# A change to a kernel

A Trainium2 kernel in raw Bass. Each change is traced through the code before it is run; then its result is given, and at the end why.

## The inputs

From the reference program:

~~~python
kernel_name = 'mk_macaron_d1_jaxref_r8_ad4abf'
_drawn_inputs = setup_inputs
def setup_inputs(seed: int=0):
    np.random.seed(seed)
    _w = jnp.asarray
    def _L0_attn_setup():
        import jax, jax.numpy as jnp
        import numpy as np
        B, N, D = (4, 512, 128)
        EPS = 1e-05
        key = jax.random.key(seed)
        kx, kq, kk, kv, ka, kg, ko = jax.random.split(key, 7)
        s = D ** (-0.5)
        return {'x': jax.random.normal(kx, (B, N, D), dtype=jnp.float32), 'gamma': jnp.ones((D,), dtype=jnp.float32), 'wq': jax.random.normal(kq, (D, D), dtype=jnp.float32) * s, 'wk': jax.random.normal(kk, (D, D), dtype=jnp.float32) * s, 'wv': jax.random.normal(kv, (D, D), dtype=jnp.float32) * s, 'wa': jax.random.normal(ka, (D, 2 * D), dtype=jnp.float32) * s, 'wg': jax.random.normal(kg, (D, D), dtype=jnp.float32) * s, 'wo': jax.random.normal(ko, (D, D), dtype=jnp.float32) * s}
    _L0_attn_in = _L0_attn_setup()
    def _L0_ffn_setup():
        import jax, jax.numpy as jnp
        import numpy as np
        B, S, D, E, H = (2, 128, 128, 16, 256)
        TOP_K = 2
        TEMP = 1.0
        key = jax.random.key(seed)
        ks = jax.random.split(key, 4)
        sc_d = 1.0 / np.sqrt(D)
        sc_h = 1.0 / np.sqrt(H)
        return {'x': jax.random.normal(ks[0], (B, S, D), dtype=jnp.float32), 'Wr': jax.random.normal(ks[1], (D, E), dtype=jnp.float32) * sc_d, 'br': jnp.zeros((E,), dtype=jnp.float32), 'W1': jax.random.normal(ks[2], (E, D, H), dtype=jnp.float32) * sc_d, 'b1': jnp.zeros((E, H), dtype=jnp.float32), 'W2': jax.random.normal(ks[3], (E, H, D), dtype=jnp.float32) * sc_h, 'b2': jnp.zeros((E, D), dtype=jnp.float32)}
    _L0_ffn_in = _L0_ffn_setup()
    _d = {'L0_attn_x': _L0_attn_in['x'], 'L0_attn_gamma': _L0_attn_in['gamma'], 'L0_attn_wq': _L0_attn_in['wq'], 'L0_attn_wk': _L0_attn_in['wk'], 'L0_attn_wv': _L0_attn_in['wv'], 'L0_attn_wa': _L0_attn_in['wa'], 'L0_attn_wg': _L0_attn_in['wg'], 'L0_attn_wo': _L0_attn_in['wo'], 'L0_ffn_Wr': _L0_ffn_in['Wr'], 'L0_ffn_br': _L0_ffn_in['br'], 'L0_ffn_W1': _L0_ffn_in['W1'], 'L0_ffn_b1': _L0_ffn_in['b1'], 'L0_ffn_W2': _L0_ffn_in['W2'], 'L0_ffn_b2': _L0_ffn_in['b2']}
    _x0 = _d['L0_attn_x']
    _d['L0_attn_x'] = jax.random.normal(jax.random.fold_in(jax.random.key(seed), 1), (32, 256, 128), dtype=_x0.dtype)
    del _x0
    return _d
def setup_inputs(seed=0):
    import zlib
    import numpy as np
    out = dict(_drawn_inputs(seed))
    spreads = {'L0_attn_gamma': (1.0, 0.2),
     'L0_ffn_br': (0.0, 0.1),
     'L0_ffn_b1': (0.0, 0.1),
     'L0_ffn_b2': (0.0, 0.1)}
    factors = {}
    for name, (base, spread) in spreads.items():
        noise = np.random.default_rng([zlib.crc32(name.encode()), seed]).standard_normal(out[name].shape)
        drawn = base * np.exp(spread * noise) if base else spread * noise
        out[name] = jnp.asarray(drawn.astype(out[name].dtype))
    for name, factor in factors.items():
        out[name] = (out[name] * factor).astype(out[name].dtype)
    return out
~~~

## The kernel

This version passes the check below. Parts that the changes do not touch are left out, as marked.

~~~python
import concourse.bass as bass
from concourse import mybir
from contextlib import ExitStack
P = 128
D = 128
B, N = 32, 256
E, H = 16, 256
G = 4
T = B * N // G // P
C = N // T
BG = B // G
NT = 2 * T + E
NP = NT // 2
SLOTS = 4
XBUF = 3
XBUFS = 4
LIFT = 1.0 / D
ZEROS = 4
EPS = 1e-5
TINY = 1e-18
PI = 3.141592653589793
ROOT2 = 2.0 ** 0.5
ROUND = 12582912.0
ORDER = [("N", (0, 0), None), ("N", (0, 1), None), ("R", 0, 0), ("L", 0, 1), ("P", 0, 0, 0), ("P", 0, 1, 0),
         ("G", 0, 0, 0, 4), ("L", 1, 2), ("K", 0, 0, 0), ("L", 2, 4), ("L", 4, 5), ("W", 0, 0), ("N", (0, 2), None),
         ("B0", 0, 0), ("R", 0, 1), ("P", 0, 2, 0), ("L", 5, 6), ("B", 0, 0, 0), ("K", 0, 1, 0), ("L", 6, 8),
         ("W", 0, 1), ("B", 0, 0, 1), ("B0", 0, 1), ("R", 0, 2), ("E", 0, 0, 0, 0, 24), ("G", 0, 1, 0, 4),
         ("K", 0, 2, 0), ("C", 0, 0, 0, 4), ("P", 0, 3, 0), ("E", 0, 1, 0, 0, 24), ("S", 0), ("N", None, 0),
         ("B", 0, 1, 0), ("G", 0, 2, 0, 3), ("G", 0, 2, 3, 4), ("P", 1, 0, 0), ("W", 0, 2), ("T", 0), ("B", 0, 1, 1),
         ("B0", 0, 2), ("A0", 0), ("N", (0, 3), None), ("A", 0), ("I", 0), ("G", 0, 3, 0, 2), ("H", 0),
         ("B", 0, 2, 0), ("A1", 0), ("G", 0, 3, 2, 3), ("G", 0, 3, 3, 4), ("R", 0, 3), ("C", 0, 1, 0, 1), ("J", 0),
         ("E", 0, 2, 0, 0, 8), ("AP", 0), ("K", 0, 3, 0), ("U", 0), ("A2", 0), ("C", 0, 1, 1, 4), ("P", 1, 1, 0),
         ("E", 0, 2, 0, 8, 24), ("G", 1, 0, 0, 4), ("S", 1), ("N", None, 1), ("A3", 0), ("T", 1),
         ("W", 0, 3), ("B", 0, 2, 1), ("B0", 0, 3), ("A0", 1), ("N", (1, 0), None), ("A", 1), ("I", 1),
         ("H", 1), ("B", 0, 3, 0), ("B", 0, 3, 1), ("A1", 1), ("R", 1, 0), ("J", 1), ("AP", 1), ("C", 0, 2, 0, 2),
         ("E", 0, 3, 0, 0, 8), ("K", 1, 0, 0), ("U", 1), ("A2", 1), ("C", 0, 2, 2, 4), ("E", 0, 3, 0, 8, 24),
         ("W", 1, 0), ("S", 2), ("N", None, 2), ("A3", 1), ("T", 2), ("B0", 1, 0),
# ... lines 38 to 50 left out
HALVED = ((1, 3),)
PAIRS_BY = {
# ... lines 53 to 75 left out
PRODUCTS_BY = {
# ... lines 77 to 79 left out
               ("P", 0, 2, 0): (0, 0, 0, 0, 0, 0, 0, 0, 0, 0, 0, 0, 0, 0, 0, 0, 2, 3, 4, 6, 7, 8, 10, 11, 12, 14, 15, 16, 18, 19, 20, 20),
               ("G", 0, 1, 0, 4): (20, 20, 20, 20, 20, 20, 20, 20, 20, 20, 20, 20, 20, 20, 20, 20, 20, 20, 20, 20, 20, 20, 20, 20, 20, 20, 20, 20, 20, 20, 20, 20),
               ("P", 0, 3, 0): (20, 20, 20, 20, 20, 20, 20, 20, 20, 20, 20, 20, 20, 20, 20, 20, 20, 20, 20, 20, 20, 20, 21, 23, 24, 26, 27, 29, 30, 32, 33, 34),
               ("G", 0, 2, 0, 3): (36, 38, 39, 41, 42, 44, 44, 44, 44, 44, 44, 44, 44, 44, 44, 44, 44, 44, 44, 44, 44, 44, 44, 44),
               ("G", 0, 2, 3, 4): (44, 44, 44, 44, 44, 44, 44, 44),
               ("P", 1, 0, 0): (44, 44, 44, 44, 44, 44, 44, 44, 44, 44, 44, 44, 44, 44, 44, 44, 44, 44, 44, 44, 44, 44, 44, 44, 44, 44, 44, 44, 44, 44, 46, 47),
               ("G", 0, 3, 0, 2): (49, 50, 52, 53, 55, 56, 58, 59, 61, 62, 63, 65, 66, 68, 68, 68),
               ("G", 0, 3, 2, 3): (68, 68, 68, 68, 68, 68, 68, 68), ("G", 0, 3, 3, 4): (68, 68, 68, 68, 68, 68, 68, 68),
               ("P", 1, 1, 0): (68, 68, 68, 68, 68, 68, 68, 68, 68, 68, 68, 68, 68, 68, 68, 68, 68, 68, 68, 68, 68, 68, 68, 68, 68, 68, 68, 68, 68, 68, 70, 71),
               ("G", 1, 0, 0, 4): (73, 74, 76, 77, 79, 80, 82, 83, 85, 86, 88, 89, 91, 92, 92, 92, 92, 92, 92, 92, 92, 92, 92, 92, 92, 92, 92, 92, 92, 92, 92, 92),
               ("P", 1, 2, 0): (92, 92, 92, 92, 92, 92, 92, 92, 92, 92, 92, 92, 92, 92, 92, 92, 92, 92, 92, 92, 92, 92, 92, 92, 92, 92, 92, 92, 92, 92, 92, 92),
               ("G", 1, 1, 0, 1): (92, 92, 92, 92, 92, 92, 92, 92), ("G", 1, 1, 1, 2): (92, 92, 92, 92, 92, 92, 92, 92),
               ("G", 1, 1, 2, 3): (92, 92, 92, 92, 92, 92, 92, 92), ("G", 1, 1, 3, 4): (92, 92, 92, 92, 92, 92, 92, 92),
               ("P", 1, 3, 0): (92, 92, 92, 92, 92, 92, 92, 92, 92, 92, 92, 92, 92, 92, 92, 92, 92, 92, 92, 92, 92, 92, 92, 92),
               ("P", 1, 3, 1): (92, 92, 92, 92, 92, 92, 92, 92),
               ("G", 1, 2, 0, 4): (92, 92, 92, 92, 92, 92, 92, 92, 92, 92, 92, 92, 92, 92, 92, 92, 92, 92, 92, 92, 92, 92, 92, 92, 92, 92, 92, 92, 92, 92, 92, 92),
               ("G", 1, 3, 0, 3): (92, 92, 92, 92, 92, 92, 92, 92, 92, 92, 92, 92, 92, 92, 92, 92, 92, 92, 92, 92, 92, 92, 92, 92),
               ("G", 1, 3, 3, 4): (92, 92, 92, 92, 92, 92, 92, 92)}
SLOT = {(f, g, 0): g for f in range(2) for g in range(G)}
SLOT.update({(f, g, 1): (g + 1) % G for f, g in HALVED})
TILES = {(f, g, h): (T * 3 // 4, T // 4)[h] if (f, g) in HALVED else T for f, g, h in SLOT}
def build(nc, x, gamma, wq, wk, wv, wa, wg, wo, wr, br, w1, b1, w2, b2, out):
    f32, bf16, i32, u32 = mybir.dt.float32, mybir.dt.bfloat16, mybir.dt.int32, mybir.dt.uint32
    ALU = mybir.AluOpType
    ACT = mybir.ActivationFunctionType
    AX = mybir.AxisListType
    ds = bass.ds
    add, sub, mult = ALU.add, ALU.subtract, ALU.mult
    x_v = x.rearrange("(g b) (c l) d -> g (b c) l d", g=G, l=T)
    out_v = out.rearrange("(g b) (c l) d -> g (b c) l d", g=G, l=T)
    rows_in = [nc.dram_tensor(f"rows_in{i}", (NT * P, D + 1), f32, kind="Internal").ap() for i in range(G)]
    rows_out = [nc.dram_tensor(f"rows_out{i}", (NT * P, D), f32, kind="Internal").ap() for i in range(G)]
    up_weights = nc.dram_tensor("up_weights", (E, D, H), f32, kind="Internal").ap()
    kind_no = {}
    turned = {}
    biases = {}
    routes, projected, pairs_before = {}, {}, {}
    psum_before = {}
    pairs_by = {}
    pairs_at = {}
    ranks_by = {}
    gathers = []
    seen, last, pairs = {}, None, 0
    for st in ORDER:
        if st[0] == "E":
            pairs_at[st] = pairs
            pairs += st[5] - st[4]
            pairs_by[st[1:4]] = pairs
# ... lines 128 to 138 left out
        if st[0] in ("R", "T", "A", "E", "A3"):
            last = st
    def rows_put(f, g, half):
        if half == 1:
            return XBUF + HALVED.index((f, g)), 16 * TILES[f, g, 1]
        rn = kind_no[("R", f, g)]
        return rn % XBUF, 16 * sum(TILES[st[1], st[2], 0] for st in kind_no if st[0] == "R"
                                       and kind_no[st] <= rn and kind_no[st] % XBUF == rn % XBUF)
    with ExitStack() as ctx:
        def sb(name, shape, dt):
            return ctx.enter_context(nc.sbuf_tensor(name, shape, dt))
        def sem(name):
            return ctx.enter_context(nc.semaphore(name))
        X = sb("X", [P, G, T, D], f32)
        XL = sb("XL", [P, XBUF, T, D + 1], f32)
        WUP = sb("WUP", [P, SLOTS, 2, H], f32)
        W2 = sb("W2", [P, E * H], f32)
        B2 = sb("B2", [P, 2, 4 * D], f32)
        CT = sb("CT", [P, 2 * P], f32)
        WA = sb("WA", [P, 6, D], f32)
        WO = sb("WO", [P, D], f32)
        WR = sb("WR", [P, E], f32)
        BR = sb("BR", [P, E], f32)
        GM = sb("GM", [P, 1], f32)
        GS = sb("GS", [P, 1], f32)
        ident = sb("ident", [P, P], f32)
        onesf = sb("onesf", [P, E], f32)
        before = sb("before", [P, P], bf16)
# ... lines 167 to 169 left out
        IDX = sb("IDX", [P, G, T, 2], u32)
        WGT = sb("WGT", [P, G, 2, T], f32)
        TE2 = sb("TE2", [1, G, NP], i32)
        TE4 = sb("TE4", [1, G, NP // 2], i32)
        stats = sb("stats", [P, 2 * T, 6], f32)
        steps = sb("steps", [P, 3, 2 * T], f32)
        rs = sb("rs", [P, 2 * T], f32)
        nb = sb("nb", [P, 2 * T], f32)
        XT = sb("XT", [P, T * D], f32)
# ... lines 179 to 184 left out
        nte = sb("nte", [P, E], f32)
        cum = sb("cum", [P, E], f32)
        basee = sb("basee", [P, E], f32)
        rowf = sb("rowf", [P, T, 2], f32)
        xs = sb("xs", [P, XBUFS, 4, D + 1], f32)
        xsT = sb("xsT", [P, 2, 2 * P], f32)
        hidT = sb("hidT", [P, 2, 4 * P], f32)
        eo = sb("eo", [P, 2, 4, D], f32)
        got = sb("got", [P, 2, T, D], f32)
        kv = sb("kv", [P, T * P], f32)
        cr = sb("cr", [P, T * P], f32)
        ci = sb("ci", [P, T * P], f32)
        qg = sb("qg", [P, T * P], f32)
        S = sb("S", [P, 4 * T * P], f32)
        marks = sb("marks", [P, 2, T, E + 1], f32)
        W = T * P
        tmp = [S[:, i * W:(i + 1) * W] for i in range(4)]
        XN = cr[:].rearrange("p (l d) -> p l d", l=T)
        def by_time(buf):
            return buf.rearrange("p (c l) -> p l c", l=T)
        zeros = kv[:]
        iota_i = S[:, 0:NT].bitcast(i32)
        ones_sq = S[:, 1024:1024 + P]
        rowsT = [hidT[:, 0, :], hidT[:, 1, :], xsT[:].rearrange("p v n -> p (v n)"), hidT[:, 0, :]]
        raw_up = S[:, 2 * W:4 * W]
        raw_bias, bias_rest = got[0:E, 0, 0:2, :].rearrange("e a d -> e (a d)"), got[0:E, 0, 2:4, :].rearrange("e a d -> e (a d)")
        bias_parts = got[0:E, 0, 4:7, :].rearrange("e a d -> e (a d)").bitcast(bf16).rearrange("e (a h) -> e a h", a=3)
        bias_rows = cr[0:3, :].bitcast(bf16)
        comb = ranks[:, 0:T * E]
        LG = ranks[:, 0:T * E].rearrange("p (t e) -> p t e", t=T)
        MX = ranks[:, T * E:T * E + T * 8].rearrange("p (t m) -> p t m", t=T)
        nth = ranks[:, 2 * T * E:2 * T * E + T * (E + 1)]
        hot = marks[:, :, :, 0:E]
        m2, df = ranks[:, T * E:T * E + 2 * T], ranks[:, T * E + 2 * T:T * E + 4 * T]
        sel = ranks[:, 0:2 * T * E].rearrange("p (k t e) -> p k t e", k=2, t=T)
        pos = ranks[:, 2 * T * E:3 * T * E].rearrange("p (t e) -> p t e", t=T)
        tcmp = ranks[0:1, 0:NT * E].rearrange("p (t e) -> p t e", t=NT)
        var, vh, na = steps[:, 0, :], steps[:, 1, :], steps[:, 2, :]
# ... lines 223 to 226 left out
        ps = [ctx.enter_context(nc.psum_tensor(f"bank{i}", [P, 512], f32)) for i in range(8)]
# ... lines 228 to 251 left out
        combined = sem("combined")
        xn_ready, xnT_ps, xnT_sb = sem("xn_ready"), sem("xnT_ps"), sem("xnT_sb")
        proj_ps, proj_act, proj_dve = sem("proj_ps"), sem("proj_act"), sem("proj_dve")
        r2_ready, r_ready, log_ready, inv_ready = sem("r2_ready"), sem("r_ready"), sem("log_ready"), sem("inv_ready")
# ... lines 256 to 261 left out
        def _(sp):
            sp.dma_start(X[:, 0, :, :], x_v[0]).then_inc(x_in[0], 16)
            sp.dma_start(raw_bias, b1).then_inc(up_bias_in, 16)
            sp.dma_start(WR[:], wr).then_inc(w_in, 16)
            sp.dma_start(BR[:], br.partition_broadcast(P)).then_inc(w_in, 16)
            sp.dma_start(GM[:], gamma.rearrange("(d o) -> d o", o=1)).then_inc(w_in, 16)
            sp.dma_start(X[:, 1, :, :], x_v[1]).then_inc(x_in[1], 16)
            sp.dma_start(raw_up.rearrange("d (e h) -> d e h", e=E), w1.rearrange("e d h -> d e h")).then_inc(raw_in, 16)
            def clear(g):
                share = NT * (D + 1) // ZEROS
                for i in range(ZEROS):
                    sp.dma_start(rows_in[g].rearrange("(p t) d -> p (t d)", p=P)[:, i * share:(i + 1) * share],
                                 zeros[:, 0:share]).then_inc(zeroed[g], 16)
# ... lines 275 to 277 left out
            for part in range(3):
                sp.dma_start(bias_rows[part:part + 1, :].rearrange("o (e h) -> o e h", e=E),
                             bias_parts[:, part, :]).then_inc(up_bias_put, 16)
            sp.dma_start(X[:, 2, :, :], x_v[2]).then_inc(x_in[2], 16)
            for c in range(2):
                sp.dma_start(W2[:].rearrange("h (e c o) -> h e c o", e=E, c=2)[:, :, c, :],
# ... lines 284 to 289 left out
            sp.dma_start(WA[:, 4:6, :], wa.rearrange("d (a c) -> d a c", a=2)).then_inc(wa_in, 16)
            sp.dma_start(WO[:], wo).then_inc(wa_in, 16)
            clear(1)
            sp.dma_start(X[:, 3, :, :], x_v[3]).then_inc(x_in[3], 16)
            clear(2)
            clear(3)
# ... lines 296 to 299 left out
            sp.wait_ge(up_put, up_parts)
            def experts(at, f, g, half, lo, hi):
                slot, loads = SLOT[f, g, half], (hi - lo) // 2
                def load_weights(d, v, old=True):
                    words = sp.value_load(TE4[0:1, slot, ds(d + lo // 2, 1)], min_val=0, max_val=E ** 4 - 1)
                    for h in range(2):
                        u = 2 * v + h
                        if old:
                            sp.wait_ge(hid_sb, at + (h - 3) + d * 2)
                        for a in range(2):
                            e = (words // E ** (2 * h + a)) % E if 2 * h + a < 3 else words // E ** 3
                            sp.dma_start(WUP[:, u, a, :],
                                         up_weights[ds(e, 1), :, :].rearrange("o d h -> (o d) h")).then_inc(up_in[u], 16)
                def rows(d, v, old):
                    if old:
                        sp.wait_ge(eo_sb, at - 6 + d * 2)
                    sp.dma_start(xs[:, v, :, :],
                                 rows_in[slot][ds((d + lo // 2) * 4 * P, 4 * P), :].rearrange("(q p) d -> p q d", p=P)).then_inc(xs_in[v], 16)
                def buf(d):
                    return (at // 2 + d) % XBUFS
                def step(d):
                    if d + 1 < loads:
                        rows(d + 1, buf(d + 1), at > 0 or d + 1 >= XBUFS)
                    load_weights(d, d % 2, at > 0 or d >= 2)
                sp.wait_ge(experts_ready, kind_no[("K", f, g, half)] + 1)
                load_weights(0, 0, at > 0)
                which, count = rows_put(f, g, half)
                sp.wait_ge(scattered[which], count)
                rows(0, buf(0), at > 0)
                for d in range(1, min(4, loads)):
                    if d == 1:
                        rows(1, buf(1), at > 0)
                    step(d)
                turns = max(0, loads - 5) // 4
                if turns:
                    with sp.Fori(0, turns) as q:
                        for d in range(4, 8):
                            rows(q * 4 + d + 1, buf(d + 1), True)
                            load_weights(q * 4 + d, d % 2)
                for d in range(4 + 4 * turns, loads):
                    step(d)
            waiting = []
            for st in ORDER:
                if st[0] == "E":
                    experts(pairs_at[st], *st[1:])
                    for cn, g in waiting:
                        sp.wait_ge(combined, 4 * (cn + 1))
                        sp.dma_start(out_v[g], X[:, g, :, :]).then_inc(stored, 16)
                    waiting = []
                if st[0] == "C" and st[1] == 1 and st[4] == 4:
                    waiting.append((gathers.index(st[1:3]), st[2]))
            for cn, g in waiting:
                for i in range(4):
                    sp.wait_ge(combined, 4 * cn + i + 1)
                    quarter = slice(i * T // 4, (i + 1) * T // 4)
                    sp.dma_start(out_v[g][:, quarter, :], X[:, g, quarter, :]).then_inc(stored, 16)
            sp.wait_ge(stored, 16 * (G + 3 * len(waiting)))
            for u in range(2):
                sp.wait_ge(eo_out[u], 16 * (pairs // SLOTS))
        @block.gpsimd
        def _(pool):
            chain = [0]
            def link(ins):
                chain[0] += 1
                ins.then_inc(pool_chain, 1)
                pool.wait_ge(pool_chain, chain[0])
# ... lines 366 to 375 left out
            link(pool.memset(keep[:], 1.0))
            pool.memset(keep[:, :, 0:1], 0.0)
            pool.memset(marks[:], 0.0)
            pool.tensor_copy(iota_f[:], iota_i).then_inc(consts, 1)
            pool.memset(B2[:], 0.0).then_inc(bias_clear, 1)
            pool.wait_ge(up_bias_in, 16)
            link(pool.tensor_copy(bias_parts[:, 0, :], raw_bias))
            link(pool.tensor_tensor(bias_rest, raw_bias, bias_parts[:, 0, :], sub))
            link(pool.tensor_copy(bias_parts[:, 1, :], bias_rest))
            pool.tensor_tensor(bias_parts[:, 2, :], bias_rest, bias_parts[:, 1, :], sub).then_inc(up_bias_split, 1)
            waited = [0, 0]
            def keep_behind(st, i):
                if i % 1 == 0 and PAIRS_BY[st][i // 1] > waited[0]:
                    waited[0] = PAIRS_BY[st][i // 1]
                    pool.wait_ge(eo_sb, waited[0])
                if i % 1 == 0 and PRODUCTS_BY[st][i // 1] > waited[1]:
                    waited[1] = PRODUCTS_BY[st][i // 1]
                    pool.wait_ge(proj_ps, waited[1])
            def scatter(n, m, f, g, half):
                slot, tiles = SLOT[f, g, half], TILES[f, g, half]
                b, (which, _) = kind_no[("R", f, g)] % XBUF, rows_put(f, g, half)
                first = T - tiles if half else 0
                parts = [range(first, first + tiles // 2), range(first + tiles // 2, first + tiles)]
                pool.wait_ge(rows_ready, n + 1)
                pool.wait_ge(zeroed[slot], 16 * ZEROS)
                for i, part in enumerate(parts):
                    for j in part:
                        keep_behind(("P", f, g, half), j - first)
                        pool.indirect_dma_start(rows_in[slot], bass.IndirectOffsetOnAxis(IDX[:, g, j, 0:1], 0),
                                                XL[:, b, j, :], None).then_inc(first_put[i], 16)
                for i, part in enumerate(parts):
                    pool.wait_ge(first_put[i], 8 * sum(TILES[st[1:]] for st in kind_no if st[0] == "P" and kind_no[st] <= m))
                    mine = slice(part[0], part[-1] + 1)
                    link(pool.tensor_copy(XL[:, b, mine, D:D + 1], WGT[:, g, 1, mine].unsqueeze(2)))
                    for j in part:
                        keep_behind(("P", f, g, half), tiles + j - first)
                        pool.indirect_dma_start(rows_in[slot], bass.IndirectOffsetOnAxis(IDX[:, g, j, 1:2], 0),
                                                XL[:, b, j, :], None).then_inc(scattered[which], 16)
            def gather(n, f, g, lo, hi):
                half = lo * T // 4 // TILES[f, g, 0]
                rows = (2 * TILES[f, g, half] + E - 1) * P
                for u in range(2):
                    pool.wait_ge(eo_out[u], 16 * (pairs_by[f, g, half] // SLOTS))
                for j in range(lo * T // 4, hi * T // 4):
                    if n > 0 and j % 4 == 0:
                        pool.wait_ge(combined, (n - 1) * 4 + j // 4 + 1)
                    for k in range(2):
                        keep_behind(("G", f, g, lo, hi), 2 * j - lo * T // 2 + k)
                        pool.indirect_dma_start(got[:, k, j, :], None, rows_out[SLOT[f, g, half]][0:rows, :],
                                                bass.IndirectOffsetOnAxis(IDX[:, g, j, k:k + 1], 0)).then_inc(got_in[j // 4], 16)
            for st in ORDER:
                if st[0] == "P":
                    scatter(kind_no[("K",) + st[1:]], kind_no[st], *st[1:])
                if st[0] == "G":
                    gather(gathers.index(st[1:3]), *st[1:])
        @block.scalar
        def _(act):
            def normalize(normed, g):
                act.wait_ge(norm_ready, normed)
                for j in range(T // 2, T):
                    ins = act.activation(XN[:, j, :], X[:, g, j, :], ACT.Identity,
                                         scale=rs[:, T + j:T + j + 1], bias=nb[:, T + j:T + j + 1])
                    if j % 4 == 3:
                        ins.then_inc(xn_ready_act, 1)
            def route(n):
                for i in range(4):
                    act.wait_ge(xt_ps, 4 * n + i + 1)
                    if i == 3:
                        act.wait_ge(first_logits, n + 1)
                    act.activation(rowsT[i], ps[i][:], ACT.Copy).then_inc(xt_sb, 1)
            def weigh(n):
                act.wait_ge(gap_ready, n + 1)
                act.activation(gexp[:], gap[:], ACT.Exp).then_inc(gap_exp, 1)
            def turn_comb(n):
                if n > 0:
                    act.wait_ge(bias_ps, 4 * n)
                act.wait_ge(ct_ps, n + 1)
                act.activation(CT[:], ps[4][:, 0:2 * P], ACT.Copy).then_inc(ct_sb, 1)
            def experts(at, f, g, half, lo, hi):
                pairs = hi - lo
                def tiles_of(m, static):
                    return 1 if static and m + lo == TILES[f, g, half] + E // 2 - 1 else 2
                def gelu(m, v, tiles):
                    act.wait_ge(hid_ps, at + m + 1)
                    act.activation(hidT[:, v, 0:tiles * 2 * P], ps[2 + v][:, 0:tiles * 2 * P], ACT.Gelu).then_inc(hid_sb, 1)
                def move_eo(m, u, buf, tiles, q=None):
                    act.wait_ge(eo_ps, at + m + 1)
                    if q is not None and u % 2 == 0:
                        act.wait_ge(eo_out[u // 2], 16 * (at // SLOTS + q))
                    for a in range(tiles):
                        t = u % 2 * 2 + a
                        ins = act.activation(eo[:, u // 2, t, :], ps[6 + u % 2][:, a * D:(a + 1) * D], ACT.Copy,
                                             scale=xs[:, buf, t, D:D + 1])
                    ins.then_inc(eo_sb, 1)
                def store(m, u, tiles=4):
                    act.wait_ge(eo_sb, at + m + 2)
                    act.dma_start(rows_out[SLOT[f, g, half]][ds((m + lo) * 2 * P, tiles * P), :].rearrange("(q p) d -> p q d", p=P),
                                  eo[:, u // 2, 0:tiles, :]).then_inc(eo_out[u // 2], 16)
                def move_xsT(m, v, tiles=2):
                    act.wait_ge(xsT_ps, at + m + 1)
                    act.activation(xsT[:, v, 0:tiles * P], ps[v][:, 0:tiles * P], ACT.Copy).then_inc(xsT_sb, 1)
                def step(m, u, q, static):
                    w = u % SLOTS
                    if not static or m < pairs:
                        gelu(m, u % 2, tiles_of(m, static))
                    if u % 2 == 1 and (not static or m >= 3):
                        store(m - 3, (u - 3) % SLOTS)
                    if not static or m + 2 < pairs:
                        move_xsT(m + 2, u % 2, tiles_of(m + 2, static))
                    if not static or m >= 1:
                        late = q + (w - 1) // SLOTS
                        move_eo(m - 1, (u - 1) % SLOTS, (at + u - 1) // 2 % XBUFS, tiles_of(m - 1, static), late if not static or late + at > 0 else None)
                move_xsT(0, 0)
                move_xsT(1, 1)
                first = min(pairs, SLOTS if at else 2 * SLOTS)
                turns = max(0, pairs - SLOTS - first) // (2 * SLOTS)
                for m in range(first):
                    step(m, m, m // SLOTS, True)
                if turns:
                    with act.Fori(0, turns) as q:
                        for u in range(first, first + 2 * SLOTS):
                            step(q * 2 * SLOTS + u, u, q * 2 + u // SLOTS, False)
                for m in range(first + turns * 2 * SLOTS, pairs + 1):
                    step(m, m, m // SLOTS, True)
                store(pairs - 2, (pairs - 2) % SLOTS, 2 + tiles_of(pairs - 1, True))
            def turn(n):
                for i in range(4):
                    act.wait_ge(xnT_ps, 4 * n + i + 1)
                    act.activation(by_time(XT[:])[:, 4 * i:4 * i + 4, :], ps[i][:].rearrange("p (l c) -> p l c", l=4), ACT.Copy,
                                   scale=GS[:, 0:1]).then_inc(xnT_sb, 1)
            def product(n, k):
                act.wait_ge(proj_ps, 24 * n + k + 1)
                return ps[turns_of[k % 6]][:]
            def attention(n):
                for blk in range(4):
                    cols = slice(blk * 512, (blk + 1) * 512)
                    for w, part in enumerate((cr, ci)):
                        there = product(n, 2 * blk + w)
                        act.activation(part[:, cols], there, ACT.Copy)
                        act.activation(tmp[w][:, cols], there, ACT.Square).then_inc(proj_act, 1)
                for blk in range(4):
                    there = product(n, 8 + 2 * blk)
                    act.activation(kv[:, blk * 512:(blk + 1) * 512], there, ACT.Copy).then_inc(proj_act, 1)
                act.wait_ge(proj_act, 16 * n + 8)
                act.activation(tmp[3], cr[:], ACT.Abs)
                act.wait_ge(r2_ready, n + 1)
                act.activation(tmp[2], tmp[0], ACT.Sqrt).then_inc(r_ready, 1)
            def gates(n):
                for blk in range(4):
                    cols = slice(blk * 512, (blk + 1) * 512)
                    act.activation(qg[:, cols], product(n, 17 + 2 * blk), ACT.Silu).then_inc(proj_act, 1)
            def invert(n):
                act.wait_ge(d_ready, n + 1)
                act.activation(tmp[0], tmp[3], ACT.Ln).then_inc(log_ready, 1)
                act.wait_ge(log_ready, n + 1)
                act.activation(tmp[0], tmp[0], ACT.Exp, scale=-1.0).then_inc(inv_ready, 1)
            def angle(n):
                act.wait_ge(r_ready, n + 1)
                act.activation(tmp[1], tmp[2], ACT.Sigmoid).then_inc(m_ready, 1)
                act.wait_ge(t_ready, n + 1)
                act.activation(tmp[3], ci[:], ACT.Arctan).then_inc(s_ready, 1)
            def turns(n):
                act.wait_ge(f_ready, n + 1)
                act.activation(ci[:], tmp[0], ACT.Sin).then_inc(half_ready, 1)
                act.activation(cr[:], tmp[0], ACT.Sin, scale=2.0)
                act.wait_ge(half_ready, n + 1)
                act.activation(ci[:], ci[:], ACT.Square, scale=ROOT2).then_inc(trig_ready, 1)
            def lift_router():
                act.wait_ge(wr_ps, 1)
                act.activation(WR[:], ps[6][:, 0:E], ACT.Copy).then_inc(wr_sb, 1)
            def lift_up(lo, hi):
                for i in range(lo, hi):
                    act.wait_ge(up_ps, i + 1)
                    act.activation(raw_up[:, i * 512:(i + 1) * 512], ps[6 + i % 2][:], ACT.Copy).then_inc(up_sb, 1)
            act.wait_ge(w_in, router_weights)
            act.activation(GS[:], GM[:], ACT.Copy, scale=float(D) ** 0.5).then_inc(gs_ready, 1)
            act.wait_ge(gs_ready, 1)
            lift_router()
# ... lines 554 to 579 left out
        def _(pe):
            def free_products(st):
                old = psum_before[st]
                if old is not None and old[0] == "A":
                    pe.wait_ge(proj_act, 16 * (kind_no[old] + 1))
                    pe.wait_ge(proj_dve, 8 * (kind_no[old] + 1))
            def free_outputs(st):
                if pairs_before[st] > 0:
                    pe.wait_ge(eo_sb, pairs_before[st])
            def free_biases(st):
                if biases[st] > 0:
                    pe.wait_ge(biased, 2 * biases[st])
                if turned[st] > 0:
                    pe.wait_ge(ct_sb, turned[st])
            def free_sums(st):
                if projected[st] > 0:
                    pe.wait_ge(x_added, 4 * projected[st])
# ... lines 597 to 623 left out
            def rank(st, n):
                pe.wait_ge(mask_ready, n + 1)
                if biases[st] > 0:
                    pe.wait_ge(biased, 2 * biases[st])
                flat = mask[:].rearrange("p t e -> p (t e)")
                pe.matmul(ps[5][:, 0:T * E], before[:], flat, start=True, stop=True)
                pe.matmul(ps[5][:, T * E:2 * T * E], ones[:], flat, start=True, stop=True).then_inc(rank_ps, 1)
            def lift_up(lo, hi):
                if lo == 0:
                    pe.wait_ge(raw_in, raw_parts)
                    pe.wait_ge(up_bias_put, 3 * 16)
                for i in range(lo, hi):
                    if i >= 2:
                        pe.wait_ge(up_sb, i - 1)
                    pe.matmul(ps[6 + i % 2][:], centre[:], raw_up[:, i * 512:(i + 1) * 512], start=True, stop=False)
                    pe.matmul(ps[6 + i % 2][:], ones[0:3, :], bias_rows[:, i * 512:(i + 1) * 512],
                              start=False, stop=True).then_inc(up_ps, 1)
            def free_pair(st):
                pe.wait_ge(logits_read, routes[st])
                if ranks_by[st] > 0:
                    pe.wait_ge(rank_read, ranks_by[st])
                if biases[st] > 0:
                    pe.wait_ge(biased, 2 * biases[st])
                free_sums(st)
            def turn_comb(st, n):
                pe.wait_ge(comb_ready, n + 1)
                free_pair(st)
                for h in range(2):
                    ins = pe.transpose(ps[4][:, h * P:(h + 1) * P], comb[:, h * P:(h + 1) * P], ident[:])
                ins.then_inc(ct_ps, 1)
            def put_bias(st, m, half):
                if m == 0:
                    pe.wait_ge(bias_in, 8 * 16)
                pe.wait_ge(ct_sb, turned[st])
                free_pair(st)
                for i in range(2):
                    pe.matmul(ps[5 - i][:], CT[:, half * P:(half + 1) * P], B2[:, i, :],
                              start=True, stop=True).then_inc(bias_ps, 1)
            def experts(st, f, g, half, lo, hi):
                at, pairs, slot = pairs_at[st], hi - lo, SLOT[f, g, half]
                free_products(st)
                pe.wait_ge(experts_ready, kind_no[("K", f, g, half)] + 1)
                if at == 0:
                    pe.wait_ge(down_in, down_weights)
                def tiles_of(m, static):
                    return 1 if static and m + lo == TILES[f, g, half] + E // 2 - 1 else 2
                def turn_x(m, u, q, tiles=2):
                    buf = (at + u) // 2 % XBUFS
                    if u % 2 == 0:
                        pe.wait_ge(xs_in[buf], 16 * (q + 1))
                    for a in range(tiles):
                        ins = pe.transpose(ps[u % 2][:, a * P:(a + 1) * P], xs[:, buf, u % 2 * 2 + a, 0:D], ident[:])
                    ins.then_inc(xsT_ps, 1)
                def up(m, u, q, tiles):
                    u %= SLOTS
                    pe.wait_ge(up_in[u], 32 * (at // SLOTS + q + 1))
                    pe.wait_ge(xsT_sb, at + m + 1)
                    for a in range(tiles):
                        for c in range(2):
                            k = 2 * a + c
                            ins = pe.matmul(ps[2 + u % 2][:, k * P:(k + 1) * P], WUP[:, u, a, c * P:(c + 1) * P],
                                            xsT[:, u % 2, a * P:(a + 1) * P], start=True, stop=True)
                    ins.then_inc(hid_ps, 1)
                def experts_of(m):
                    both = pe.value_load(TE2[0:1, slot, ds(m + lo, 1)], min_val=0, max_val=E * E - 1)
                    return both % E, both // E
                def down(m, v, pair, old, static, tiles):
                    pe.wait_ge(hid_sb, at + m + 1)
                    if static and m == 0:
                        free_sums(st)
                    if old:
                        pe.wait_ge(eo_sb, at + m - 1)
                    for a, e in enumerate(pair[:tiles]):
                        o = ps[6 + v][:, a * D:(a + 1) * D]
                        for c in range(2):
                            ins = pe.matmul(o, hidT[:, v, (2 * a + c) * P:(2 * a + c + 1) * P],
                                            W2[:, ds(e * H + c * D, D)], start=(c == 0), stop=(c == 1))
                    ins.then_inc(eo_ps, 1)
                def step(m, u, q, static):
                    if not static or m < pairs:
                        up(m, u, 2 * q + u // SLOTS, tiles_of(m, static))
                    if not static or m >= 1:
                        pair = experts_of(m - 1)
                    if not static or m + 2 < pairs:
                        turn_x(m + 2, u + 2, q + (at + u + 2) // (2 * XBUFS), tiles_of(m + 2, static))
                    if not static or m >= 1:
                        down(m - 1, (u - 1) % 2, pair, not static or at + m >= 3, static, tiles_of(m - 1, static))
# ... lines 711 to 721 left out
            def turn(st, n):
                free_products(st)
                for i in range(4):
                    if i < 2:
                        pe.wait_ge(xn_ready, 2 * n + i + 1)
                    else:
                        pe.wait_ge(xn_ready_act, 2 * n + i - 1)
                    for j in range(4):
                        ins = pe.transpose(ps[i][:, j * P:(j + 1) * P], XN[:, 4 * i + j, :], ident[:])
                    ins.then_inc(xnT_ps, 1)
            def attention(st, n, some):
# ... lines 733 to 735 left out
                for k in some:
                    w, blk = products[k]
                    if k == 0:
                        free_outputs(st)
                        free_sums(st)
                        pe.wait_ge(xnT_sb, 4 * (n + 1))
                    if k >= 6:
                        old, old_blk = products[k - 6]
# ... lines 744 to 746 left out
                            pe.wait_ge(proj_act, 16 * n + 8 + old_blk + 1)
                        elif old == 1:
                            pe.wait_ge(proj_act, 16 * n + 12 + old_blk + 1)
                        elif old == 0:
                            pe.wait_ge(proj_dve, 8 * n + 4 + old_blk + 1)
                        else:
                            pe.wait_ge(proj_act, 16 * n + k - 5)
                    pe.matmul(ps[turns_of[k % 6]][:], WA[:, w, :], XT[:, blk * 512:(blk + 1) * 512],
                              start=True, stop=True).then_inc(proj_ps, 1)
            def project(st, n, g):
                free_products(st)
                free_outputs(st)
                free_biases(st)
                pe.wait_ge(logits_read, routes[st])
                pe.wait_ge(rank_read, ranks_by[st])
                pe.wait_ge(y_ready, n + 1)
                for i in range(4):
                    for j in range(4):
                        ins = pe.matmul(ps[4 + i][:, j * D:(j + 1) * D], by_time(kv[:])[:, 4 * i + j, :], WO[:],
                                        start=True, stop=True)
                    ins.then_inc(wo_ps, 1)
            for st in ORDER:
                if st[0] == "R":
                    route(st, kind_no[st])
                if st[0] == "K" and st[3] == 0:
                    rank(st, kind_no[("R",) + st[1:3]])
                if st[0] == "L":
                    lift_up(st[1], st[2])
                if st[0] == "E":
                    experts(st, *st[1:])
                if st[0] == "B0":
                    turn_comb(st, kind_no[st])
                if st[0] == "B":
                    put_bias(st, kind_no[st], st[3])
                if st[0] == "T":
                    turn(st, kind_no[st])
                if st[0] == "A0":
# ... lines 784 to 789 left out
        def _(dve):
            chain = [0]
            def link(ins, times=1):
                chain[0] += times
                ins.then_inc(dve_chain, 1)
                dve.wait_ge(dve_chain, chain[0])
            def measure(g, col):
                for j in range(T):
                    ins = dve.bn_stats(stats[:, col + j, :], X[:, g, j, :])
                link(ins)
            def norm(n, router, ga):
# ... lines 801 to 819 left out
                dve.tensor_scalar(vh[:, c], var[:, c], -0.5, None, mult)
                link(dve.tensor_scalar(rs[:, c].bitcast(i32), var[:, c].bitcast(i32), -0.5, float(0x5f3759df), mult, add))
                for _ in range(3):
                    link(dve.tensor_tensor(na[:, c], rs[:, c], rs[:, c], mult))
# ... lines 824 to 839 left out
                if ga is not None:
# ... lines 841 to 845 left out
                    normalize(ga, XN, T, T // 2, xn_ready)
            def normalize(g, out, col, tiles, ready):
                for j in range(tiles):
                    ins = dve.tensor_scalar(out[:, j, :], X[:, g, j, :], rs[:, col + j:col + j + 1], nb[:, col + j:col + j + 1],
                                            mult, add)
                    if j % 4 == 3:
                        ins.then_inc(ready, 1)
# ... lines 853 to 880 left out
            def rank(n, f, g, half):
                slot, tiles = SLOT[f, g, half], TILES[f, g, half]
                mine = slice(T - tiles if half else 0, T if half else tiles)
                if half == 0:
                    r = kind_no[("R", f, g)]
# ... lines 886 to 890 left out
                    dve.tensor_tensor(WGT[:, g, 1, :], WGT[:, g, 0, :], gexp[:], mult)
                link(dve.memset(off[:] if tiles < T else off[:, :, 0:1], 0.0))
                dve.wait_ge(rank_ps, kind_no[("R", f, g)] + 1)
                counts = ps[5][:, T * E:2 * T * E].rearrange("p (t e) -> p e t", t=T)
# ... lines 895 to 924 left out
            def weigh(g):
                for k in range(2):
                    ins = dve.tensor_tensor(hot[:, k, :, :], hot[:, k, :, :],
                                            WGT[:, g, k, :].unsqueeze(2).broadcast_to([P, T, E]), mult)
                link(ins)
                dve.tensor_tensor(LG[:], hot[:, 0, :, :], hot[:, 1, :, :], add).then_inc(comb_ready, 1)
            def add_bias(m, g, half):
                for i in range(2):
                    dve.wait_ge(bias_ps, 2 * m + i + 1)
                    xq = X[:, g, half * 8 + 4 * i:half * 8 + 4 * i + 4, :].rearrange("p t d -> p (t d)")
                    dve.tensor_tensor(xq, ps[5 - i][:], xq, add).then_inc(biased, 1)
                dve.wait_ge(biased, 2 * m + 2)
            def combine(n, g, lo, hi):
                for q in range(lo, hi):
                    dve.wait_ge(got_in[q], 16 * 8 * (n + 1))
                    xq = X[:, g, 4 * q:4 * q + 4, :]
                    link(dve.tensor_tensor(xq, got[:, 0, 4 * q:4 * q + 4, :], xq, add))
                    dve.tensor_tensor(xq, got[:, 1, 4 * q:4 * q + 4, :], xq, add).then_inc(combined, 1)
                dve.wait_ge(combined, 4 * n + hi)
            def attention(n, g):
                dve.wait_ge(proj_act, 16 * n + 8)
                dve.scalar_tensor_tensor(out=tmp[0], in0=tmp[0], scalar=TINY * TINY, in1=tmp[1],
                                         op0=add, op1=add).then_inc(r2_ready, 1)
                for blk in range(4):
                    cols = slice(blk * 512, (blk + 1) * 512)
                    dve.wait_ge(proj_act, 16 * n + 8 + blk + 1)
                    dve.wait_ge(proj_ps, 24 * n + 8 + 2 * (blk + 1))
                    dve.tensor_tensor(kv[:, cols], ps[turns_of[(9 + 2 * blk) % 6]][:], kv[:, cols], mult).then_inc(proj_dve, 1)
            def distance(n):
                dve.wait_ge(r_ready, n + 1)
                dve.tensor_tensor(tmp[3], tmp[3], tmp[2], add).then_inc(d_ready, 1)
                for blk in range(4):
                    cols = slice(blk * 512, (blk + 1) * 512)
                    dve.wait_ge(proj_act, 16 * n + 12 + blk + 1)
                    dve.wait_ge(proj_ps, 24 * n + 16 + 2 * (blk + 1))
                    dve.tensor_tensor(qg[:, cols], ps[turns_of[(16 + 2 * blk) % 6]][:], qg[:, cols], mult).then_inc(proj_dve, 1)
            def gate(n):
                dve.wait_ge(inv_ready, n + 1)
                link(dve.tensor_tensor(tmp[3], tmp[3], tmp[0], mult))
                link(dve.scalar_tensor_tensor(out=tmp[0], in0=tmp[3], scalar=2.0, in1=tmp[0], op0=sub, op1=mult))
                dve.tensor_tensor(ci[:], ci[:], tmp[0], mult).then_inc(t_ready, 1)
            def phase(n):
# ... lines 967 to 978 left out
                link(dve.tensor_scalar(XT[:], XT[:], ROUND, -PI, sub, mult))
                dve.tensor_tensor(tmp[0], tmp[0], XT[:], add).then_inc(f_ready, 1)
            def scan(n):
                dve.wait_ge(m_ready, n + 1)
# ... lines 983 to 994 left out
                dve.wait_ge(proj_dve, 8 * (n + 1))
                dve.tensor_tensor(kv[:], XT[:], qg[:], mult).then_inc(y_ready, 1)
            def add_attention(n, g):
                for i in range(4):
                    dve.wait_ge(wo_ps, 4 * n + i + 1)
                    xq = X[:, g, 4 * i:4 * i + 4, :].rearrange("p t d -> p (t d)")
                    dve.tensor_tensor(xq, ps[4 + i][:], xq, add).then_inc(x_added, 1)
                dve.wait_ge(x_added, 4 * (n + 1))
# ... lines 1003 to 1029 left out
_INS = ["L0_attn_x", "L0_attn_gamma", "L0_attn_wq", "L0_attn_wk", "L0_attn_wv", "L0_attn_wa", "L0_attn_wg", "L0_attn_wo",
        "L0_ffn_Wr", "L0_ffn_br", "L0_ffn_W1", "L0_ffn_b1", "L0_ffn_W2", "L0_ffn_b2"]
def kernel(**inputs):
# ... lines 1033 to 1037 left out
    for name in _INS:
        a = np.ascontiguousarray(inputs[name])
        arrays["in_" + name] = a
        args.append(nc.dram_tensor("in_" + name, a.shape, mybir.dt.from_np(a.dtype), kind="ExternalInput").ap())
    args.append(nc.dram_tensor("out_0", (B, N, D), mybir.dt.float32, kind="ExternalOutput").ap())
# ... lines 1043 to 1045 left out
~~~

## The check

Each version is built for the chip and then run in the instruction-level simulator with its race detector on. The run must end, and the outputs must be finite and agree with the reference within bounds. A version can fail by a data race, a semaphore race, a deadlock, NaN or inf, wrong values, a read of memory that it has not written, or a refusal by the build. The simulator fills memory that was never written with NaN and refuses most reads of bytes that still belong to an earlier tile.

## Change 1, to the kernel above

~~~diff
--- before.py
+++ after.py
@@ -16,6 +16,7 @@
 XBUFS = 4
 LIFT = 1.0 / D
 ZEROS = 4
+IDLE = 272
 EPS = 1e-5
 TINY = 1e-18
 PI = 3.141592653589793
@@ -95,18 +96,43 @@
                ("G", 1, 2, 0, 4): (92, 92, 92, 92, 92, 92, 92, 92, 92, 92, 92, 92, 92, 92, 92, 92, 92, 92, 92, 92, 92, 92, 92, 92, 92, 92, 92, 92, 92, 92, 92, 92),
                ("G", 1, 3, 0, 3): (92, 92, 92, 92, 92, 92, 92, 92, 92, 92, 92, 92, 92, 92, 92, 92, 92, 92, 92, 92, 92, 92, 92, 92),
                ("G", 1, 3, 3, 4): (92, 92, 92, 92, 92, 92, 92, 92)}
+APART = {
+            ('P', 0, 0, 0): (1, 1, 1, 1, 1, 1, 1, 1, 1, 1, 1, 1, 1, 1, 1, 1, 1, 1, 1, 1, 1, 1, 1, 1, 1, 1, 1, 1, 1, 1, 1, 1),
+            ('P', 0, 1, 0): (1, 1, 1, 1, 1, 1, 1, 1, 1, 1, 1, 1, 1, 1, 1, 1, 1, 1, 1, 1, 1, 1, 1, 1, 1, 1, 1, 1, 1, 1, 1, 1),
+            ('G', 0, 0, 0, 4): (1, 1, 1, 1, 1, 1, 1, 1, 1, 1, 1, 1, 1, 1, 1, 1, 1, 1, 1, 1, 1, 1, 1, 1, 1, 1, 1, 1, 1, 1, 1, 1),
+            ('P', 0, 2, 0): (1, 1, 1, 1, 1, 1, 1, 1, 1, 1, 1, 1, 1, 1, 1, 1, 1, 1, 1, 1, 1, 1, 1, 1, 1, 1, 1, 1, 1, 1, 1, 1),
+            ('G', 0, 1, 0, 4): (1, 1, 1, 1, 1, 1, 1, 1, 1, 1, 1, 1, 1, 1, 1, 1, 1, 1, 1, 1, 1, 1, 1, 1, 1, 1, 1, 1, 1, 1, 1, 1),
+            ('P', 0, 3, 0): (1, 1, 1, 1, 1, 1, 1, 1, 1, 1, 1, 1, 1, 1, 1, 1, 1, 1, 1, 1, 1, 1, 1, 1, 1, 1, 1, 1, 1, 1, 1, 1),
+            ('G', 0, 2, 0, 3): (1, 1, 1, 1, 1, 1, 1, 1, 1, 1, 1, 1, 1, 1, 1, 1, 1, 1, 1, 1, 1, 1, 1, 1),
+            ('G', 0, 2, 3, 4): (1, 1, 1, 1, 1, 1, 1, 1),
+            ('P', 1, 0, 0): (1, 1, 1, 1, 1, 1, 1, 1, 1, 1, 1, 1, 1, 1, 1, 1, 1, 1, 1, 1, 1, 1, 1, 1, 1, 1, 1, 1, 1, 1, 1, 1),
+            ('G', 0, 3, 0, 2): (1, 1, 1, 1, 1, 1, 1, 1, 1, 1, 1, 1, 1, 1, 1, 1),
+            ('G', 0, 3, 2, 3): (1, 1, 1, 1, 1, 1, 1, 1),
+            ('G', 0, 3, 3, 4): (1, 1, 1, 1, 1, 1, 1, 1),
+            ('P', 1, 1, 0): (1, 1, 1, 1, 1, 1, 1, 1, 1, 1, 1, 1, 1, 1, 1, 1, 1, 1, 1, 1, 1, 1, 1, 1, 1, 1, 1, 1, 1, 1, 1, 1),
+            ('G', 1, 0, 0, 4): (1, 1, 1, 1, 1, 1, 1, 1, 1, 1, 1, 1, 1, 1, 1, 1, 1, 1, 1, 1, 1, 1, 1, 1, 1, 1, 1, 1, 1, 1, 1, 1),
+            ('P', 1, 2, 0): (1, 1, 1, 1, 1, 1, 1, 1, 1, 1, 1, 1, 1, 1, 1, 1, 1, 1, 1, 1, 1, 1, 1, 1, 1, 1, 1, 1, 1, 1, 1, 1),
+            ('G', 1, 1, 0, 1): (1, 1, 1, 1, 1, 1, 1, 1),
+            ('G', 1, 1, 1, 2): (1, 1, 1, 1, 1, 1, 1, 1),
+            ('G', 1, 1, 2, 3): (1, 1, 1, 1, 1, 1, 1, 1),
+            ('G', 1, 1, 3, 4): (1, 1, 1, 1, 1, 1, 1, 1),
+            ('P', 1, 3, 0): (1, 1, 1, 1, 1, 1, 1, 1, 1, 1, 1, 1, 1, 1, 1, 1, 1, 1, 1, 1, 1, 1, 1, 1),
+            ('P', 1, 3, 1): (1, 1, 1, 1, 1, 1, 1, 1),
+            ('G', 1, 2, 0, 4): (1, 1, 1, 1, 1, 1, 1, 1, 1, 1, 1, 1, 1, 1, 1, 1, 1, 1, 1, 1, 1, 1, 1, 1, 1, 1, 1, 1, 1, 1, 1, 1),
+            ('G', 1, 3, 0, 3): (1, 1, 1, 1, 1, 1, 1, 1, 1, 1, 1, 1, 1, 1, 1, 1, 1, 1, 1, 1, 1, 1, 1, 1),
+            ('G', 1, 3, 3, 4): (1, 1, 1, 1, 1, 1, 1, 1)}
 SLOT = {(f, g, 0): g for f in range(2) for g in range(G)}
 SLOT.update({(f, g, 1): (g + 1) % G for f, g in HALVED})
 TILES = {(f, g, h): (T * 3 // 4, T // 4)[h] if (f, g) in HALVED else T for f, g, h in SLOT}
 def build(nc, x, gamma, wq, wk, wv, wa, wg, wo, wr, br, w1, b1, w2, b2, out):
-    f32, bf16, i32, u32 = mybir.dt.float32, mybir.dt.bfloat16, mybir.dt.int32, mybir.dt.uint32
+    f32, bf16, i32, u32, u8 = mybir.dt.float32, mybir.dt.bfloat16, mybir.dt.int32, mybir.dt.uint32, mybir.dt.uint8
     ALU = mybir.AluOpType
     ACT = mybir.ActivationFunctionType
     AX = mybir.AxisListType
     ds = bass.ds
     add, sub, mult = ALU.add, ALU.subtract, ALU.mult
-    x_v = x.rearrange("(g b) (c l) d -> g (b c) l d", g=G, l=T)
-    out_v = out.rearrange("(g b) (c l) d -> g (b c) l d", g=G, l=T)
+    x_v = x.rearrange("(g b) (l p) d -> g p (b l) d", g=G, p=P)
+    out_v = out.rearrange("(g b) (l p) d -> g p (b l) d", g=G, p=P)
     rows_in = [nc.dram_tensor(f"rows_in{i}", (NT * P, D + 1), f32, kind="Internal").ap() for i in range(G)]
     rows_out = [nc.dram_tensor(f"rows_out{i}", (NT * P, D), f32, kind="Internal").ap() for i in range(G)]
     up_weights = nc.dram_tensor("up_weights", (E, D, H), f32, kind="Internal").ap()
@@ -200,8 +226,6 @@
         W = T * P
         tmp = [S[:, i * W:(i + 1) * W] for i in range(4)]
         XN = cr[:].rearrange("p (l d) -> p l d", l=T)
-        def by_time(buf):
-            return buf.rearrange("p (c l) -> p l c", l=T)
         zeros = kv[:]
         iota_i = S[:, 0:NT].bitcast(i32)
         ones_sq = S[:, 1024:1024 + P]
@@ -391,6 +415,9 @@
                 if i % 1 == 0 and PRODUCTS_BY[st][i // 1] > waited[1]:
                     waited[1] = PRODUCTS_BY[st][i // 1]
                     pool.wait_ge(proj_ps, waited[1])
+            def keep_apart(st, i):
+                if APART[st][i]:
+                    pool.value_load(TE2[0:1, 0, 0:1], min_val=0, max_val=255)
             def scatter(n, m, f, g, half):
                 slot, tiles = SLOT[f, g, half], TILES[f, g, half]
                 b, (which, _) = kind_no[("R", f, g)] % XBUF, rows_put(f, g, half)
@@ -403,6 +430,7 @@
                         keep_behind(("P", f, g, half), j - first)
                         pool.indirect_dma_start(rows_in[slot], bass.IndirectOffsetOnAxis(IDX[:, g, j, 0:1], 0),
                                                 XL[:, b, j, :], None).then_inc(first_put[i], 16)
+                        keep_apart(("P", f, g, half), j - first)
                 for i, part in enumerate(parts):
                     pool.wait_ge(first_put[i], 8 * sum(TILES[st[1:]] for st in kind_no if st[0] == "P" and kind_no[st] <= m))
                     mine = slice(part[0], part[-1] + 1)
@@ -411,6 +439,7 @@
                         keep_behind(("P", f, g, half), tiles + j - first)
                         pool.indirect_dma_start(rows_in[slot], bass.IndirectOffsetOnAxis(IDX[:, g, j, 1:2], 0),
                                                 XL[:, b, j, :], None).then_inc(scattered[which], 16)
+                        keep_apart(("P", f, g, half), tiles + j - first)
             def gather(n, f, g, lo, hi):
                 half = lo * T // 4 // TILES[f, g, 0]
                 rows = (2 * TILES[f, g, half] + E - 1) * P
@@ -423,6 +452,7 @@
                         keep_behind(("G", f, g, lo, hi), 2 * j - lo * T // 2 + k)
                         pool.indirect_dma_start(got[:, k, j, :], None, rows_out[SLOT[f, g, half]][0:rows, :],
                                                 bass.IndirectOffsetOnAxis(IDX[:, g, j, k:k + 1], 0)).then_inc(got_in[j // 4], 16)
+                        keep_apart(("G", f, g, lo, hi), 2 * j - lo * T // 2 + k)
             for st in ORDER:
                 if st[0] == "P":
                     scatter(kind_no[("K",) + st[1:]], kind_no[st], *st[1:])
@@ -501,8 +531,7 @@
             def turn(n):
                 for i in range(4):
                     act.wait_ge(xnT_ps, 4 * n + i + 1)
-                    act.activation(by_time(XT[:])[:, 4 * i:4 * i + 4, :], ps[i][:].rearrange("p (l c) -> p l c", l=4), ACT.Copy,
-                                   scale=GS[:, 0:1]).then_inc(xnT_sb, 1)
+                    act.activation(XT[:, i * 512:(i + 1) * 512], ps[i][:], ACT.Copy, scale=GS[:, 0:1]).then_inc(xnT_sb, 1)
             def product(n, k):
                 act.wait_ge(proj_ps, 24 * n + k + 1)
                 return ps[turns_of[k % 6]][:]
@@ -762,7 +791,7 @@
                 pe.wait_ge(y_ready, n + 1)
                 for i in range(4):
                     for j in range(4):
-                        ins = pe.matmul(ps[4 + i][:, j * D:(j + 1) * D], by_time(kv[:])[:, 4 * i + j, :], WO[:],
+                        ins = pe.matmul(ps[4 + i][:, j * D:(j + 1) * D], kv[:, (4 * i + j) * P:(4 * i + j + 1) * P], WO[:],
                                         start=True, stop=True)
                     ins.then_inc(wo_ps, 1)
             for st in ORDER:
~~~

### Trace

1. The diff, hunk by hunk.
   - `IDLE = 272` and `u8` are new names that no printed line uses.
   - `APART` has one entry of ones per Pool indirect DMA.
   - `x_v` and `out_v` get another token-to-partition map, which touches the DRAM side of X loads and output stores.
   - `by_time` goes.
   - `keep_apart` is new on Pool: a `value_load` of `TE2[0:1, 0, 0:1]` after each scatter and gather DMA.
   - `turn` on ScalarE writes XT in contiguous 512-column blocks from banks 0 to 3.
   - `project` on TensorE takes contiguous 128-column blocks of kv into banks 4 to 7.
   - No semaphore is added or removed.

2. The new DRAM view. T = 32*256/4/128 = 16, BG = 8. In "g p (b l) d", l counts 256/128 = 2 and b counts 8, so (b l) has 16 entries, as X[:, g] needs. The b step is 256*128 = 32768 elements and the l step is 128*128 = 16384; 2*16384 = 32768, so the pair merges into one dim. Each descriptor run is 128 floats. Partition p, tile j = 2b+l now holds time l*128+p of batch b. The store uses the same map, and `out_v[g][:, quarter, :]` slices the 16 tiles legally.

3. Does XT keep its column order? Before, `by_time` put tile l, partition c at column 16c+l, which was b*256+time under the old map. Now bank i holds tiles 4i to 4i+3, each 128 columns, copied to i*512. Tile 0, p 0 goes to column 0; tile 5 (b=2, l=1), p 3 goes to 5*128+3 = 643 = 2*256+131; tile 15, p 127 goes to 2047. All equal b*256+time. The scan therefore sees the same order, so the left-out scan lines need no change on that account.

4. Does `project` return to the same tokens? Columns (4i+j)*P to +128 of kv are tile 4i+j in partition order, and the output partitions are those 128 tokens. `add_attention` adds bank 4+i to X tiles 4i to 4i+3. The mapping agrees. The stationary operand is [128,128] with unit step. Each output is 128 columns inside one bank, with the same waits as before.

5. Does the router or expert part depend on the old map? Rows carry their indices in `IDX[:, g, j, k]`, written and read by the same (p, j). `add_bias` and `combine` work by tile. Ranks may come out in another order, but NT = 2T+E = 48 tiles hold any assignment: 32 full tiles' worth plus at most one partial tile per expert. The values do not depend on the order.

6. APART indexing. `scatter` uses j-first, up to tiles-1, and tiles+j-first, up to 2*tiles-1. Entries have 32 ones for 16 tiles, 24 for the 12-tile half and 8 for the 4-tile half. `gather` uses 2*j - lo*T//2 + k: for (0,3,2,3), j = 8 to 11, the index runs 16-16 = 0 to 7, length 8. No lookup fails. Every entry is 1, so every indirect DMA is followed by a load.

7. `keep_apart` reads SBUF: TE2 slot 0, partition 0, pair 0. The result is discarded, but the read is real. Its element is in [0, 255] when it holds two experts, as the existing PE range `E * E - 1` says. Who writes it? TE2 is the pair table that PE reads only after `experts_ready`; `rank` computes it per slot, although its writing lines are left out. Pool's scatter waits `rows_ready` and `zeroed`, never `experts_ready`.

8. First trip: P(0,0,0). Pool waits `rows_ready` 1, issues the DMA for j=0, then reads TE2. Is the table complete then? PE and SP use a separate semaphore, `experts_ready`, for TE2 and TE4. `tcmp` occupies `ranks[0:1, 0:768]`, the same bytes as `sel` (0 to 511) and `pos` (512 to 767). That layout is compatible with the table coming after the row positions, in which case this load is unordered with the write, or reads it before it exists. The order of the two increments is in left-out lines, so this stays a possibility.

9. A middle trip, which rests less on hidden lines. Slot 0 is rewritten by K(1,0,0), since SLOT[1,0,0] = 0. On VectorE, that rank follows `("C", 0, 2, 0, 2)` in ORDER. This combine waits `got_in[0]` and `got_in[1]` at 16*8*3 = 384, which covers gathers of group 2 for j = 0 to 7. On Pool, G(0,2,0,3) then continues with j = 8 to 11, and G(0,2,3,4) with j = 12 to 15, each followed by a load of TE2 slot 0. These 16 loads come before P(1,0,0), whose wait is for this very K.

10. What would order those 16 reads before VectorE's write? The load has no `.then_inc`. Later Pool increments that carry it are `got_in[2]` and `got_in[3]`, awaited in `("C", 0, 2, 2, 4)`, after K(1,0,0). `keep_behind` makes Pool wait on `eo_sb` and `proj_ps`, the opposite direction; it tends to push the loads later. `rows_ready` from K(1,0,0) does not order the write after the earlier loads. The old protection of the table concerned its PE reader; Pool had not been one. The Trainium skill's overview says engines run in parallel and synchronise only through semaphores, and that unsynchronised access to one memory is a hazard.

11. Could the left-out start of `rank` wait on G(0,2)'s last quarters? None of its printed operands (WGT, gexp, off, bank 5) needs group 2's gathers, and the combine that awaits them is a separate later entry. Nothing printed closes the pair.

12. Remaining neighbours: a Pool load sits between DMA issues and touches neither XL nor got. The `link` copy of XL column D remains behind `first_put`. No new PSUM access comes from Pool.

13. Weighing: the layout hunks agree with one another and give unchanged results. The fault is the unguarded Pool read of TE2 slot 0 against VectorE's rewrite in K(1,0,0), with a possible earlier one at K(0,0,0) that could instead appear as a read of unwritten memory. The simulator's race detector is expected to report the read-write pair. The remaining doubt is the hidden part of `rank` and whether register loads are tracked. Forecast: a data race.

Verdict before the run: it fails with a data race (chance of passing: 23 in 100).

### Result

The version read memory that it had not written, or went out of bounds.

~~~text
RuntimeError: Attempt to read data for sbuf tensor TE2 (id: 26) accessed memory that's uninitialized
~~~

## Trying a fix

Step 8 names it: TE2 in the message is `keep_apart`'s load before the table exists. A repair needs an integer word written before every load and never rewritten, which also cures step 9. `ident[0, 1]`, zero and likely constant, precedes `rows_ready` through TensorE's transposes.

~~~diff
--- before.py
+++ after.py
@@ -418,5 +418,5 @@
             def keep_apart(st, i):
                 if APART[st][i]:
-                    pool.value_load(TE2[0:1, 0, 0:1], min_val=0, max_val=255)
+                    pool.value_load(ident[0:1, 1:2].bitcast(i32), min_val=0, max_val=255)
             def scatter(n, m, f, g, half):
                 slot, tiles = SLOT[f, g, half], TILES[f, g, half]
~~~

The loads stay in place but read a zero word that is likely complete before the first transpose, and so before the first scatter. TensorE only reads `ident` beside them, so no rewrite races. No SBUF space is added. The risks are a hidden writer of `ident`, a load that refuses the bitcast view, and a second fault in the new token layout, which the early stop hid. The trace found that layout consistent, so a pass is likelier. Chance of passing: 83 in 100.

The patched version passed the check.

The run confirms that the loads of `ident[0:1, 1:2]` meet only written bytes, and it reported no race; the patched version was not run on a chip. The lines that write `ident` are left out, so the try rested on a guess. The check bears out that the word is written before the first load and that no write of it races with a load; it does not show that the word is never rewritten. The try asked for more than a repair needs: a Pool wait for the table, with VectorE made to wait for the loads before each rewrite, would also do. The patch cures the fault, adds no wait and gives up no printed part of the change. The token layout passed too, though not alone.

## Why change 1 failed

The rule, no read of never-written memory, comes from the check and the message. Before the change no printed Pool line read the pair table, and its printed reader waits for `experts_ready`, which no printed Pool line does. On a chip the loaded number is discarded and no printed line uses it, so only the checker objects, unless `min_val` and `max_val` are enforced at run time, which neither code nor skill page settles.

The trace in hindsight. Step 8 found the cause: "this load is unordered with the write, or reads it before it exists". It then left it as "a possibility", and step 13 ranked the later rewrite of slot 0 first.

Met first, though, is the first Pool load. No earlier K writes slot 0, `rows_ready` and `experts_ready` are separate semaphores, and Pool waits only on the former. `tcmp` lying over `sel` and `pos` in `ranks` also points to the table being made after the row positions. Those printed lines favoured a read of unwritten bytes over a race.

The race of steps 9 and 10 was not reached by the failing run, and its count is one short. The load after j = 7, k = 1 also follows the DMA that raises `got_in[1]`, so 17 loads, not 16, lack the cover. In the same way the load after j = 15, k = 1 follows the last DMA of that gather, so neither `got_in[2]` nor `got_in[3]` carries it, contrary to step 10. No run shown tested this race, and the lines that write TE2 are left out. The patched version has no Pool read of TE2 in its printed lines, so neither fault remains there.

Step 7 omitted the waits of `keep_behind` in `scatter`; they supply no cover for this first load.

To carry over. When an added instruction reads a table merely to take up time, look for the semaphore its other readers wait on, and check the new engine's earliest read against the table's first write before weighing later rewrites.
